# A change to a kernel

A Trainium2 kernel in Tile for eight cores. Each change is traced through the code before it is run; then its result is given, and at the end why.

## The inputs

From the reference program:

~~~python
kernel_name = 'mk_seq_postln_d1_jaxref_r8_c81600'
~~~

The reference program's inputs, by name, type and shape, before any split over the cores:

~~~text
L0_attn_x: bfloat16 [32, 256, 128]
L0_attn_Wq: bfloat16 [512, 128]
L0_attn_Wk: bfloat16 [512, 128]
L0_attn_Wv: bfloat16 [1024, 128]
L0_ffn_w1_w: bfloat16 [512, 128]
L0_ffn_w1_s: bfloat16 [512]
L0_ffn_w2_w: bfloat16 [512, 128]
L0_ffn_w2_s: bfloat16 [512]
L0_ffn_h1_w: bfloat16 [512, 512]
L0_ffn_h1_s: bfloat16 [512]
L0_ffn_h2_w: bfloat16 [512, 512]
L0_ffn_h2_s: bfloat16 [512]
L0_ffn_w3_w: bfloat16 [128, 512]
L0_ffn_w3_s: bfloat16 [128]
~~~

## The kernel

This version passes the check below.

~~~python
from concourse import bass, mybir
from concourse.libnrt import (
    PhysicalAddress,
    get_dma_mask_from_physical,
    logical_to_physical_core_id,
)
from concourse.masks import make_identity
AF = mybir.ActivationFunctionType
ALU = mybir.AluOpType
BF = mybir.dt.bfloat16
F32 = mybir.dt.float32
ET = mybir.EngineType
B, H, EPS = 4, 8, 1e-5
GROUPS = ((0, 1, 2), (3, 4, 5), (6, 7))
BANK = 2048
WARM = 18
ORDER = """
QK_0_0_0/v/0 QK_0_0_3/v/1 QK_0_1_0/s/2 QK_0_1_3/s/3 QK_0_0_1/v/4 FH_0_2/-/ V_0_1_1/v/5 S_1_0/-/6 S_0_0/-/0 V_3_0_1/v/2
QK_0_1_1/v/4 QK_0_0_2/s/3 V_0_1_0/s/5 QK_0_1_2/v/2 V_0_0_0/v/6 QK_1_0_1/v/7 V_1_1_1/s/4 S_0_1/-/0 S_0_2/-/2
QK_1_1_1/v/5 V_0_0_1/s/6 QK_1_1_2/v/4 V_1_1_0/v/7 PP_0_0/-/0 S_0_3/-/4 S_1_2/-/2 PP_0_1/-/6 V_1_0_1/s/0 PP_0_2/-/4
PS_0_0/-/ PS_0_1/-/ PS_0_2/-/ V_2_0_1/s/1 S_1_3/-/2 S_1_1/-/6 V_1_0_0/v/0 V_2_0_0/v/1 QK_1_0_2/v/4 V_3_1_0/s/5
PP_1_2/-/2 PS_0_3/-/ QK_1_1_0/s/0 QK_1_0_0/v/1 S_3_1/-/6 FH_0_1/-/ PP_1_1/-/4 S_2_2/-/2 S_2_1/-/6 V_2_1_0/s/0 LNA_0/-/
PS_1_1/-/ V_3_1_1/v/1 PP_1_0/-/4 PS_1_0/-/ LNB_0/-/ V_2_1_1/s/2 S_2_0/-/6 S_3_0/-/0 PS_1_2/-/ QK_1_0_3/v/3 PP_2_1/-/4
X1T_0/s/2 PS_1_3/-/ PP_2_0/-/6 L0_0_1/-/3,2 V_3_0_0/s/0 QK_1_1_3/s/1 FH_0_0/-/ S_3_2/-/4 LNA_1/-/ FH_0_3/-/ PS_2_0/-/
PP_3_0/-/6 S_3_3/-/0 PP_3_1/-/2 LNB_1/-/ L0_0_0/-/4,5 S_2_3/-/0 FH_1_3/-/ PP_3_2/-/6 HS_3_0/-/2 X1T_1/s/3 PP_2_2/-/0
HS_2_0/-/4 L0_1_1/-/3,5 FH_1_2/-/ HS_3_1/-/ L0_1_0/-/6,7 PS_2_1/-/ HS_3_2/-/ H1_0_1/-/0 FH_1_0/-/ FH_1_1/-/ LNA_3/-/
FLAG/-/ H1_0_0/-/3 HS_2_1/-/ LNA_2/-/ LNB_3/-/ H1_1_0/-/5 FLAGPE/-/3 FLAGV/-/ LNB_2/-/ H1_1_1/-/1 X1T_3/v/5 IF/-/
H2_0_0/-/6 X1T_2/v/7 L0_3_1/-/0,1 H2_0_1/-/2 L0_2_0/-/3,4 L0_2_1/-/5,0 L0_3_0/-/7,2 H2_1_1/-/1 FW3/-/ L3_0/-/3
H2_1_0/-/6 H1_2_1/-/4 L3_1/-/5 LNC_0/-/ H1_2_0/-/2 H1_3_1/-/4 H2_2_1/-/1 H1_3_0/-/2 LNC_1/-/ H2_2_0/-/4 LND_0/-/
H2J_0_1/-/0 H2J_0_0/-/1 L3_2/-/7 H2J_1_1/-/4 H2J_1_0/-/6 L3J_0/-/3 L3J_1/-/4 LND_1/-/ GA_0/-/ LNC_2/-/ LNCJ_0/-/
LNCJ_1/-/ LND_2/-/ GA_1/-/ LNDJ_0/-/ GA_2/-/ LNDJ_1/-/ GA_3/-/
"""
HEADSUM = (4, 4, 1, 0)
def input_shard_spec():
    return {"L0_attn_x": (("core_a", "core_b", "hbm"), None, None)}
def kernel(tc, ins, outs):
    nc = tc.nc
    out = outs[0]
    x = ins["L0_attn_x"]
    with (
        tc.sbuf_pool(name="const", bufs=1) as cp,
        tc.sbuf_pool(name="work", bufs=2) as wp,
        tc.sbuf_pool(name="pt", bufs=6) as pp,
        tc.psum_pool(name="psum", bufs=1) as ps,
    ):
        uid = [0]
        def bank(b, shape, dt=F32):
            uid[0] += 1
            return ps.tile(shape, dt, name=f"ps{uid[0]}", tag=f"ps{uid[0]}", offset=b * BANK)
        xT = cp.tile([128, B, 256], BF, name="xT")
        xn = cp.tile([128, B, 2, 128], BF, name="xn")
        wqn = cp.tile([128, 4, 128], BF, name="wqn")
        wkn = cp.tile([128, 4, 128], BF, name="wkn")
        wqT = cp.tile([128, 512], BF, name="wqT")
        wkT = cp.tile([128, 512], BF, name="wkT")
        wvT = cp.tile([128, 8, 128], BF, name="wvT")
        wr = [cp.tile([128, 512], BF, name="w1r"), cp.tile([128, 512], BF, name="w2r")]
        hr = [cp.tile([128, 4, 512], BF, name="h1r"), cp.tile([128, 4, 512], BF, name="h2r")]
        w3r = cp.tile([128, 4, 128], BF, name="w3r")
        w1T = cp.tile([128, 512], BF, name="w1T")
        w2T = cp.tile([128, 512], BF, name="w2T")
        h1T = cp.tile([128, 4, 512], BF, name="h1T")
        h2T = cp.tile([128, 4, 512], BF, name="h2T")
        w3T = cp.tile([128, 4, 128], BF, name="w3T")
        srow = [cp.tile([128, n], BF, name=f"srow{i}") for i, n in enumerate((512, 512, 512, 512, 128))]
        def dmaT(o, i):
            nc.sync.dma_start(out=o, in_=i, transpose=True)
        nc.sync.dma_start(out=wqn[:], in_=ins["L0_attn_Wq"].rearrange("(p c) d -> p c d", c=4))
        nc.scalar.dma_start(out=wkn[:], in_=ins["L0_attn_Wk"].rearrange("(p c) d -> p c d", c=4))
        dmaT(xT[:, 0:2].rearrange("d b n -> d (b n)"), x[0:2].rearrange("b n d -> (b n) d"))
        dmaT(wvT[:].rearrange("i c d -> i (c d)"), ins["L0_attn_Wv"][:, :])
        dmaT(xT[:, 2:4].rearrange("d b n -> d (b n)"), x[2:4].rearrange("b n d -> (b n) d"))
        ident = cp.tile([128, 128], BF, name="ident")
        make_identity(nc, ident[:])
        kc = cp.tile([128, 4, 2], F32, name="kc")
        nc.gpsimd.memset(kc[:, :, 0:1], EPS)
        nc.gpsimd.memset(kc[:, :, 1:2], -0.5)
        ones = cp.tile([128, 1], BF, name="ones")
        nc.gpsimd.memset(ones[:], 1.0)
        V = cp.tile([128, B, 2, 8, 129], BF, name="V")
        nc.gpsimd.memset(V[:, :, :, :, 128:129].rearrange("p b m h o -> p (b m h) o"), 1.0)
        nc.sync.dma_start(out=xn[:], in_=x.rearrange("b (p j) d -> p b j d", p=128))
        for i, n in enumerate(("w1", "w2", "h1", "h2", "w3")):
            sn = ins[f"L0_ffn_{n}_s"]
            nc.sync.dma_start(out=srow[i][:], in_=sn.rearrange("(a o) -> a o", a=1).to_broadcast([128, sn.shape[0]]))
        dmaT(wr[0][:], ins["L0_ffn_w1_w"][:, :])
        dmaT(wr[1][:], ins["L0_ffn_w2_w"][:, :])
        for i, n in enumerate(("h1", "h2")):
            dmaT(hr[i][:], ins[f"L0_ffn_{n}_w"][:, :])
        dmaT(w3r[:], ins["L0_ffn_w3_w"][:, :])
        g = nc.gpsimd
        def fold_w():
            g.tensor_tensor(out=w1T[:], in0=wr[0][:], in1=srow[0][:], op=ALU.mult)
            g.tensor_tensor(out=w2T[:], in0=wr[1][:], in1=srow[1][:], op=ALU.mult)
        def fold_h(i, ic):
            g.tensor_tensor(out=(h1T, h2T)[i][:, ic, :], in0=hr[i][:, ic, :], in1=srow[2 + i][:], op=ALU.mult)
        def fold_w3():
            g.tensor_tensor(out=w3T[:], in0=w3r[:], in1=srow[4][:].unsqueeze(1).to_broadcast([128, 4, 128]), op=ALU.mult)
        def evac(o, i, eng):
            if eng == "v":
                nc.vector.tensor_copy(out=o, in_=i)
            else:
                nc.scalar.copy(out=o, in_=i)
        QT = cp.tile([128, 4, B, 256], BF, name="QT")
        KT = cp.tile([128, 4, B, 256], BF, name="KT")
        x1 = cp.tile([128, B, 2, 128], BF, name="x1")
        x1T = cp.tile([128, B, 2, 128], BF, name="x1T")
        y = cp.tile([128, B, 2, 128], BF, name="y")
        recv = cp.tile([128, 7, B, 256], BF, name="recv")
        R = cp.tile([128, B, 2, 8, 1], F32, name="R")
        def fl(t):
            return t.rearrange("p b j d -> p (b j) d")
        def fl2(t):
            return t.rearrange("p b j d -> p (b j d)")
        def xq(half):
            return xT[:, 2 * half : 2 * half + 2, :].rearrange("d b (p j) -> d b j p", j=2)
        def xk(half):
            return xT[:, 2 * half : 2 * half + 2, :].rearrange("d b n -> d (b n)")
        def qk1(w, half, c, eng, bk):
            wT, dst = ((wqT, QT), (wkT, KT))[w]
            t = bank(bk, [128, 512])
            nc.tensor.matmul(t[:], lhsT=wT[:, 128 * c : 128 * c + 128], rhs=(xk, xq)[w == 0](half), start=True, stop=True)
            evac(dst[:, c, 2 * half : 2 * half + 2].rearrange("p b n -> p (b n)"), t[:], eng)
        def v1(b, mb, k, eng, bk):
            t = bank(bk, [128, 4, 128])
            nc.tensor.matmul(t[:].rearrange("p c d -> p (c d)"), lhsT=xT[:, b, 128 * mb : 128 * mb + 128],
                             rhs=wvT[:, 4 * k : 4 * k + 4].rearrange("p c d -> p (c d)"), start=True, stop=True)
            evac(V[:, b, mb, 4 * k : 4 * k + 4, 0:128], t[:], eng)
        def ln_stats(srcs):
            n = len(srcs)
            st = wp.tile([128, 4, 6], F32, tag="st", name="st", bufs=4)
            mv = wp.tile([128, 4, 2], F32, tag="mv", name="mv", bufs=4)
            rs = wp.tile([128, 4, 1], F32, tag="rs", name="rs", bufs=4)
            for j in range(n):
                nc.vector.bn_stats(out=st[:, j, :], in_=srcs[j])
            for j in range(n):
                nc.vector.bn_aggr(out=mv[:, j, :], in_=st[:, j, :])
            nc.gpsimd.tensor_tensor(out=rs[:, 0:n], in0=mv[:, 0:n, 1:2], in1=kc[:, 0:n, 0:1], op=ALU.add)
            nc.gpsimd.tensor_tensor(out=rs[:, 0:n], in0=rs[:, 0:n], in1=kc[:, 0:n, 1:2], op=ALU.pow)
            return mv, rs
        def ln_apply(srcs, dsts, mv, rs):
            for j in range(len(srcs)):
                nc.vector.tensor_scalar(out=dsts[j], in0=srcs[j], scalar1=mv[:, j, 0:1], scalar2=rs[:, j],
                                        op0=ALU.subtract, op1=ALU.mult)
        pts, zs, accs, lns = {}, {}, {}, {}
        def scores(b, c, bk):
            t = bank(bk, [128, 2, 2, 256])
            for mb in range(2):
                for hh in range(2):
                    sl = slice(64 * hh, 64 * hh + 64)
                    nc.tensor.matmul(t[:, hh, mb, :], lhsT=KT[sl, c, b, 128 * mb : 128 * mb + 128],
                                     rhs=QT[sl, c, b, :], start=True, stop=True)
            pt = pp.tile([128, 2, 2, 256], BF, tag="pt", name="pt")
            nc.scalar.activation(out=pt[:], in_=t[:], func=AF.Exp)
            pts[b, c] = pt
        def pv(b, gi, bk):
            g = GROUPS[gi]
            n = len(g)
            if b not in zs:
                zs[b] = wp.tile([128, 2, 8, 128], BF, tag="z", name="z", bufs=3)
            t = bank(bk, [128, 2, 512])
            for nb in range(2):
                for s, h in enumerate(g):
                    for mb in range(2):
                        nc.tensor.matmul(t[:, nb, 129 * s : 129 * s + 129],
                                         lhsT=pts[b, h // 2][:, h % 2, mb, 128 * nb : 128 * nb + 128],
                                         rhs=V[:, b, mb, h, :], start=(mb == 0), stop=(mb == 1))
            o = t[:, :, 0 : 129 * n].rearrange("p b (s d) -> p b s d", d=129)
            r = R[:, b, :, g[0] : g[0] + n]
            nc.vector.reciprocal(out=r, in_=o[:, :, :, 128:129])
            nc.vector.tensor_tensor(out=zs[b][:, :, g[0] : g[0] + n, :], in0=o[:, :, :, 0:128],
                                    in1=r.to_broadcast([128, 2, n, 128]), op=ALU.mult)
        zps = {}
        def poolsum(b, i):
            z, g = zs[b], nc.gpsimd
            if HEADSUM[b] == 1:
                if b not in zps:
                    zps[b] = wp.tile([128, 2, 4, 128], BF, tag="zp", name="zp")
                g.tensor_tensor(out=zps[b][:, :, 2 * i : 2 * i + 2], in0=z[:, :, 4 * i : 4 * i + 2], in1=z[:, :, 4 * i + 2 : 4 * i + 4], op=ALU.add)
                return
            if b not in zps:
                zps[b] = wp.tile([128, 2, 4, 128], F32, tag="zq", name="zq")
            q = zps[b]
            if i < 2:
                g.tensor_tensor(out=q[:, :, 2 * i : 2 * i + 2], in0=z[:, :, 4 * i : 4 * i + 2], in1=z[:, :, 4 * i + 2 : 4 * i + 4], op=ALU.add)
            elif i == 2:
                g.tensor_tensor(out=q[:, :, 0:2], in0=q[:, :, 0:2], in1=q[:, :, 2:4], op=ALU.add)
            else:
                a = wp.tile([128, 2, 128], F32, tag="acc", name="acc")
                g.tensor_tensor(out=a[:], in0=q[:, :, 0, :], in1=q[:, :, 1, :], op=ALU.add)
                g.tensor_tensor(out=a[:], in0=a[:], in1=xn[:, b], op=ALU.add)
                accs[b] = a
        def headsum(b, gi, bk=None):
            if gi == 0:
                accs[b] = bank(bk, [128, 2, 128])
                nc.tensor.matmul(accs[b][:], lhsT=ident[:], rhs=xn[:, b], start=True, stop=False)
            if HEADSUM[b] == 1:
                parts, end = [zps[b][:, :, k, :] for k in (2 * gi, 2 * gi + 1)], gi == 1
            else:
                parts, end = [zs[b][:, :, h, :] for h in GROUPS[gi]], gi == 2
            for k, z in enumerate(parts):
                nc.tensor.matmul(accs[b][:], lhsT=ident[:], rhs=z, start=False, stop=(end and k == len(parts) - 1))
        def acc(b):
            return [accs[b][:, j, :] for j in range(2)]
        def ln1_a(b):
            lns[b] = ln_stats(acc(b))
        def ln1_b(b):
            ln_apply(acc(b), [x1[:, b, j, :] for j in range(2)], *lns[b])
        g0 = [wp.tile([128, 4, 512], BF, tag="g0", name=f"g0{i}") for i in range(2)]
        g1 = [wp.tile([128, 4, 512], BF, tag="g1", name=f"g1{i}") for i in range(2)]
        g2 = [wp.tile([128, 4, 512], BF, tag="g2", name=f"g2{i}") for i in range(2)]
        def x1t(b, eng, bk):
            t = bank(bk, [128, 2, 128], BF)
            for j in range(2):
                nc.tensor.transpose(t[:, j, :], x1[:, b, j, :], ident[:])
            evac(x1T[:, b], t[:], eng)
        def l0(b, c, banks):
            rhs = x1T[:, b].rearrange("p j d -> p (j d)")
            ta = bank(banks[0], [128, 2, 256])
            tb = bank(banks[1], [128, 2, 256])
            for t, w in ((ta, w1T), (tb, w2T)):
                for k in range(2):
                    o = 128 * (2 * c + k)
                    nc.tensor.matmul(t[:, k, :], lhsT=w[:, o : o + 128], rhs=rhs, start=True, stop=True)
            th = wp.tile([128, 2, 256], F32, tag="th", name="th", bufs=3)
            nc.scalar.activation(out=th[:], in_=ta[:], func=AF.Tanh, scale=0.5)
            sl = wp.tile([128, 2, 256], F32, tag="sl", name="sl", bufs=3)
            nc.vector.scalar_tensor_tensor(out=sl[:], in0=th[:], scalar=1.0, in1=ta[:], op0=ALU.add, op1=ALU.mult)
            cols = slice(256 * (b % 2), 256 * (b % 2) + 256)
            nc.vector.tensor_tensor(out=g0[b // 2][:, 2 * c : 2 * c + 2, cols], in0=sl[:], in1=tb[:], op=ALU.mult)
        def hidden(src, dst, wT, scale, b, op, bk, lo=0, hi=256):
            cols = slice(256 * (b % 2) + lo, 256 * (b % 2) + hi)
            t = bank(bk, [128, 2, hi - lo])
            for k in range(2):
                o = 128 * (2 * op + k)
                for ic in range(4):
                    nc.tensor.matmul(t[:, k, :], lhsT=wT[:, ic, o : o + 128], rhs=src[b // 2][:, ic, cols],
                                     start=(ic == 0), stop=(ic == 3))
            nc.scalar.activation(out=dst[b // 2][:, 2 * op : 2 * op + 2, cols], in_=t[:], func=AF.Gelu, scale=scale)
        ln2 = {}
        def l3(blocks, bk):
            t = bank(bk, [128, len(blocks), 128])
            for i, (b, j) in enumerate(blocks):
                tb = 2 * (b % 2) + j
                nc.tensor.matmul(t[:, i, :], lhsT=ident[:], rhs=x1[:, b, j, :], start=True, stop=False)
                for ic in range(4):
                    nc.tensor.matmul(t[:, i, :], lhsT=g2[b // 2][:, ic, 128 * tb : 128 * tb + 128],
                                     rhs=w3T[:, ic, :], start=False, stop=(ic == 3))
            srcs = [t[:, i, :] for i in range(len(blocks))]
            ln2[blocks[0]] = [srcs, blocks]
        def ln2_a(key):
            ln2[key].append(ln_stats(ln2[key][0]))
        def ln2_b(key):
            srcs, blocks, mr = ln2[key]
            ln_apply(srcs, [y[:, b, j, :] for b, j in blocks], *mr)
            if key != (3, 0):
                store(key[0])
        def store(b):
            nc.sync.dma_start(out=out[b].rearrange("(p j) d -> p (j d)", p=128),
                              in_=y[:, b].rearrange("p j d -> p (j d)"))
        fi = cp.tile([1, 1], mybir.dt.int32, name="fi")
        f3 = cp.tile([128, 1], BF, name="f3")
        fps = []
        def flag_rows():
            Rf = R[:].rearrange("p a b c o -> p (a b c o)")
            f1 = wp.tile([128, 64], F32, tag="f1", name="f1")
            f2 = wp.tile([128, 64], F32, tag="f2", name="f2")
            nc.vector.tensor_scalar(out=f1[:], in0=Rf, scalar1=1e-24, scalar2=None, op0=ALU.is_ge)
            nc.vector.scalar_tensor_tensor(out=f2[:], in0=Rf, scalar=1e24, in1=f1[:], op0=ALU.is_le, op1=ALU.mult)
            nc.vector.tensor_reduce(out=f3[:], in_=f2[:], axis=mybir.AxisListType.X, op=ALU.min)
        def flag_count(bk):
            fps.append(bank(bk, [1, 1]))
            nc.tensor.matmul(fps[0][:], lhsT=f3[:], rhs=ones[:], start=True, stop=True)
        def flag_value():
            nc.vector.tensor_scalar(out=fi[:], in0=fps[0][:], scalar1=127.5, scalar2=None, op0=ALU.is_lt)
        def exact_attention(b, c, z):
            qs = wp.tile([128, 256], BF, tag="qs", name="qs")
            ks = wp.tile([128, 256], BF, tag="ks", name="ks")
            nc.vector.tensor_copy(out=qs[:], in_=QT[:, bass.ds(c, 1), bass.ds(b, 1), :].rearrange("p c b n -> p (c b n)"))
            nc.vector.tensor_copy(out=ks[:], in_=KT[:, bass.ds(c, 1), bass.ds(b, 1), :].rearrange("p c b n -> p (c b n)"))
            for hh in range(2):
                sl, h = slice(64 * hh, 64 * hh + 64), bass.ds(2 * c + hh, 1)
                for nb in range(2):
                    t = bank(0, [128, 256])
                    nc.tensor.matmul(t[:], lhsT=qs[sl, 128 * nb : 128 * nb + 128], rhs=ks[sl, :], start=True, stop=True)
                    nm = wp.tile([128, 1], F32, tag="nm", name="nm")
                    nc.vector.tensor_reduce(out=nm[:], in_=t[:], axis=mybir.AxisListType.X, op=ALU.max)
                    nc.vector.tensor_scalar(out=nm[:], in0=nm[:], scalar1=-1.0, scalar2=None, op0=ALU.mult)
                    pn = wp.tile([128, 256], BF, tag="pn", name="pn")
                    nc.scalar.activation(out=pn[:], in_=t[:], func=AF.Exp, bias=nm[:, 0:1])
                    tt = bank(1, [128, 2, 128], BF)
                    for mb in range(2):
                        nc.tensor.transpose(tt[:, mb, :], pn[:, 128 * mb : 128 * mb + 128], ident[:])
                    pm = wp.tile([128, 2, 128], BF, tag="pm", name="pm")
                    nc.vector.tensor_copy(out=pm[:], in_=tt[:])
                    o = bank(2, [128, 129])
                    for mb in range(2):
                        nc.tensor.matmul(o[:], lhsT=pm[:, mb, :], rhs=V[:, bass.ds(b, 1), mb, h, :].rearrange("p b h d -> p (b h d)"),
                                         start=(mb == 0), stop=(mb == 1))
                    r = wp.tile([128, 1], F32, tag="rr", name="rr")
                    nc.vector.reciprocal(out=r[:], in_=o[:, 128:129])
                    nc.vector.tensor_scalar(out=z[:, nb, h, :].rearrange("p h d -> p (h d)"), in0=o[:, 0:128], scalar1=r[:, 0:1], scalar2=None, op0=ALU.mult)
        def exact_x1():
            with tc.For_i(0, B, 1) as b:
                z = wp.tile([128, 2, 8, 128], BF, tag="z", name="z", bufs=3)
                with tc.For_i(0, 4, 1) as c:
                    exact_attention(b, c, z)
                a = bank(3, [128, 2, 128])
                nc.tensor.matmul(a[:], lhsT=ident[:], rhs=xn[:, bass.ds(b, 1)].rearrange("p b j d -> p (b j) d"), start=True, stop=False)
                for h in range(H):
                    nc.tensor.matmul(a[:], lhsT=ident[:], rhs=z[:, :, h, :], start=False, stop=(h == H - 1))
                srcs = [a[:, j, :] for j in range(2)]
                ln_apply(srcs, [x1[:, bass.ds(b, 1), j, :].rearrange("p b d -> p (b d)") for j in range(2)], *ln_stats(srcs))
        outv = out.rearrange("(r b) (p j) d -> b p r (j d)", b=B, p=128)
        chunks = ([(0, 2, 0, 256)], [(2, 3, 0, 256)], [(3, 4, 0, 128), (3, 4, 128, 256)])
        def gather(cc, i):
            k, n = ((0, 0), (1, 0), (2, 0), (2, 1))[i]
            b0, b1, c0, c1 = chunks[k][n]
            for arm in tc.SwitchCoreId([ET.Pool, ET.SP]):
                me = arm.logical % 8
                base = arm.logical - me
                p0 = logical_to_physical_core_id(base, arm.node_id_4, trn_type="TRN2")
                if me == 0:
                    if n < len(chunks[k]) - 1:
                        continue
                    if k == 0:
                        cc.wait_entry_barrier(synchronizes=[recv[:]])
                    tot = 0
                    for r in range(1, 8):
                        src = logical_to_physical_core_id(base + r, arm.node_id_4, trn_type="TRN2")
                        tot += len(chunks[k]) * bin(get_dma_mask_from_physical(src, p0)).count("1")
                    cc.wait_inc(cc.sems[k], tot, acquire=[recv[:, :, b, :] for b in range(b0, b1)])
                    for b in range(b0, b1):
                        nc.sync.dma_start(out=outv[b][:, 1:8, :], in_=recv[:, :, b, :])
                else:
                    pa0 = PhysicalAddress.from_phys(p0, node_id=arm.node_id_4)
                    m = get_dma_mask_from_physical(arm.pa.phys, p0)
                    ysrc = y[:].rearrange("p b j d -> p b (j d)")
                    cc.remote_dma(recv[:, me - 1, b0:b1, c0:c1], ysrc[:, b0:b1, c0:c1],
                                  remote_sem=cc.sems[k], pid=pa0.pnc, routing_id=pa0.rid, dma_engine_mask=m)
        with tc.manual_schedule(engines={ET.PE, ET.Activation, ET.DVE, ET.Pool, ET.SP}):
            warm = bank(7, [128, 128])
            for _ in range(WARM):
                nc.tensor.matmul(warm[:], lhsT=ident[:], rhs=ident[:], start=True, stop=True)
            fold_w()
            def wtrans(src, dst, bk):
                t = bank(bk, [128, 8, 128], BF)
                for c in range(4):
                    nc.tensor.transpose(t[:, c, :], src[:, c, :], ident[:])
                d = dst[:].rearrange("d (p c) -> d c p", c=4)
                evac(d[:, :, 0:64], t[:, 0:4, 0:64], "s")
                evac(d[:, :, 64:128], t[:, 0:4, 64:128], "v")
            wtrans(wqn, wqT, 6)
            wtrans(wkn, wkT, 7)
            pieces = {
                "QK": lambda a, e, k: qk1(a[1], a[0], a[2], e, k[0]),
                "V": lambda a, e, k: v1(a[0], a[1], a[2], e, k[0]),
                "S": lambda a, e, k: scores(a[0], a[1], k[0]),
                "PP": lambda a, e, k: pv(a[0], a[1], k[0]),
                "PS": lambda a, e, k: poolsum(a[0], a[1]),
                "HS": lambda a, e, k: headsum(a[0], a[1], *k),
                "LNA": lambda a, e, k: ln1_a(a[0]),
                "LNB": lambda a, e, k: ln1_b(a[0]),
                "FH": lambda a, e, k: fold_h(a[0], a[1]),
                "FW3": lambda a, e, k: fold_w3(),
                "X1T": lambda a, e, k: x1t(a[0], e, k[0]),
                "L0": lambda a, e, k: l0(a[0], a[1], k),
                "H1": lambda a, e, k: hidden(g0, g1, h1T, 0.5, a[0], a[1], k[0]),
                "H2": lambda a, e, k: hidden(g1, g2, h2T, 1.0, a[0], a[1], k[0]),
                "H2J": lambda a, e, k: hidden(g1, g2, h2T, 1.0, 3, a[1], k[0], 128 * a[0], 128 * a[0] + 128),
                "L3": lambda a, e, k: l3([(a[0], 0), (a[0], 1)], k[0]),
                "L3J": lambda a, e, k: l3([(3, a[0])], k[0]),
                "LNC": lambda a, e, k: ln2_a((a[0], 0)),
                "LND": lambda a, e, k: ln2_b((a[0], 0)),
                "LNCJ": lambda a, e, k: ln2_a((3, a[0])),
                "LNDJ": lambda a, e, k: ln2_b((3, a[0])),
                "GA": lambda a, e, k: gather(cc, a[0]),
                "FLAG": lambda a, e, k: flag_rows(),
                "FLAGPE": lambda a, e, k: flag_count(k[0]),
                "FLAGV": lambda a, e, k: flag_value(),
            }
            order = [item.split("/") for item in ORDER.split()]
            order = [(n.split("_")[0], [int(v) for v in n.split("_")[1:]], e, [int(v) for v in k.split(",") if v]) for n, e, k in order]
            cut = [n for n, *_ in order].index("IF")
            for n, a, e, k in order[:cut]:
                pieces[n](a, e, k)
            flag = nc.values_load(fi[0:1, 0:1], min_val=0, max_val=1)
            with tc.collective(replica_groups=[list(range(8))], shared_outs=[recv[:]], sems=len(chunks)) as cc:
                with tc.If(flag > 0, preferred_fallthrough_block=False):
                    exact_x1()
                    for n, a, e, k in order[:cut]:
                        if n in ("X1T", "L0", "H1"):
                            pieces[n](a, e, k)
                for n, a, e, k in order[cut + 1 :]:
                    pieces[n](a, e, k)
~~~

## The check

Each version is built for the chip and then run in the instruction-level simulator with its race detector on. The run must end, and the outputs must be finite and agree with the reference within bounds. A version can fail by a data race, a semaphore race, a deadlock, NaN or inf, wrong values, a read of memory that it has not written, or a refusal by the build. The simulator fills memory that was never written with NaN and refuses most reads of bytes that still belong to an earlier tile. Tile gives a tile its slot at its first write; tiles of one tag take their slots in the order in which the code first writes them, while other ready work may be reordered; a deadlock over slots is found when the kernel is built.

## Change 1, to the kernel above

~~~diff
--- before.py
+++ after.py
@@ -15,20 +15,20 @@
 BANK = 2048
 WARM = 18
 ORDER = """
-QK_0_0_0/v/0 QK_0_0_3/v/1 QK_0_1_0/s/2 QK_0_1_3/s/3 QK_0_0_1/v/4 FH_0_2/-/ V_0_1_1/v/5 S_1_0/-/6 S_0_0/-/0 V_3_0_1/v/2
-QK_0_1_1/v/4 QK_0_0_2/s/3 V_0_1_0/s/5 QK_0_1_2/v/2 V_0_0_0/v/6 QK_1_0_1/v/7 V_1_1_1/s/4 S_0_1/-/0 S_0_2/-/2
-QK_1_1_1/v/5 V_0_0_1/s/6 QK_1_1_2/v/4 V_1_1_0/v/7 PP_0_0/-/0 S_0_3/-/4 S_1_2/-/2 PP_0_1/-/6 V_1_0_1/s/0 PP_0_2/-/4
-PS_0_0/-/ PS_0_1/-/ PS_0_2/-/ V_2_0_1/s/1 S_1_3/-/2 S_1_1/-/6 V_1_0_0/v/0 V_2_0_0/v/1 QK_1_0_2/v/4 V_3_1_0/s/5
-PP_1_2/-/2 PS_0_3/-/ QK_1_1_0/s/0 QK_1_0_0/v/1 S_3_1/-/6 FH_0_1/-/ PP_1_1/-/4 S_2_2/-/2 S_2_1/-/6 V_2_1_0/s/0 LNA_0/-/
-PS_1_1/-/ V_3_1_1/v/1 PP_1_0/-/4 PS_1_0/-/ LNB_0/-/ V_2_1_1/s/2 S_2_0/-/6 S_3_0/-/0 PS_1_2/-/ QK_1_0_3/v/3 PP_2_1/-/4
-X1T_0/s/2 PS_1_3/-/ PP_2_0/-/6 L0_0_1/-/3,2 V_3_0_0/s/0 QK_1_1_3/s/1 FH_0_0/-/ S_3_2/-/4 LNA_1/-/ FH_0_3/-/ PS_2_0/-/
-PP_3_0/-/6 S_3_3/-/0 PP_3_1/-/2 LNB_1/-/ L0_0_0/-/4,5 S_2_3/-/0 FH_1_3/-/ PP_3_2/-/6 HS_3_0/-/2 X1T_1/s/3 PP_2_2/-/0
-HS_2_0/-/4 L0_1_1/-/3,5 FH_1_2/-/ HS_3_1/-/ L0_1_0/-/6,7 PS_2_1/-/ HS_3_2/-/ H1_0_1/-/0 FH_1_0/-/ FH_1_1/-/ LNA_3/-/
-FLAG/-/ H1_0_0/-/3 HS_2_1/-/ LNA_2/-/ LNB_3/-/ H1_1_0/-/5 FLAGPE/-/3 FLAGV/-/ LNB_2/-/ H1_1_1/-/1 X1T_3/v/5 IF/-/
-H2_0_0/-/6 X1T_2/v/7 L0_3_1/-/0,1 H2_0_1/-/2 L0_2_0/-/3,4 L0_2_1/-/5,0 L0_3_0/-/7,2 H2_1_1/-/1 FW3/-/ L3_0/-/3
-H2_1_0/-/6 H1_2_1/-/4 L3_1/-/5 LNC_0/-/ H1_2_0/-/2 H1_3_1/-/4 H2_2_1/-/1 H1_3_0/-/2 LNC_1/-/ H2_2_0/-/4 LND_0/-/
-H2J_0_1/-/0 H2J_0_0/-/1 L3_2/-/7 H2J_1_1/-/4 H2J_1_0/-/6 L3J_0/-/3 L3J_1/-/4 LND_1/-/ GA_0/-/ LNC_2/-/ LNCJ_0/-/
-LNCJ_1/-/ LND_2/-/ GA_1/-/ LNDJ_0/-/ GA_2/-/ LNDJ_1/-/ GA_3/-/
+QK_0_0_0/v/0 QK_0_0_1/s/1 QK_0_1_0/s/2 QK_0_1_1/v/3 QK_0_0_2/s/4 QK_0_1_3/s/5 QK_0_1_2/s/6 V_2_1_0/v/7 V_0_0_0/v/0
+S_0_0/-/2 S_1_1/-/4 V_0_1_1/v/1 QK_0_0_3/v/7 V_0_0_1/s/6 QK_1_1_0/v/0 V_0_1_0/v/1 S_0_1/-/2 S_0_2/-/4 V_1_0_1/v/7
+QK_1_0_0/v/6 V_1_1_1/s/0 QK_1_1_2/v/1 PP_0_0/-/2 S_0_3/-/4 S_1_0/-/6 PP_0_1/-/0 S_1_3/-/4 PP_0_2/-/2 V_1_0_0/s/6
+QK_1_1_1/s/7 FH_0_2/-/ FW_0/-/ QK_1_0_3/v/0 V_1_1_0/v/1 FH_1_1/-/ S_3_0/-/4 S_1_2/-/2 S_2_0/-/6 QK_1_0_1/v/0 FH_1_2/-/
+V_2_1_1/v/1 PS_0_0/-/ PP_1_0/-/4 PS_0_1/-/ PS_0_2/-/ PS_0_3/-/ QK_1_0_2/s/0 FW_1/-/ PP_1_2/-/2 LNA_0/-/ V_2_0_0/s/1
+QK_1_1_3/s/6 V_2_0_1/v/7 S_2_1/-/4 PP_1_1/-/0 S_2_2/-/2 FH_0_3/-/ PS_1_0/-/ LNB_0/-/ S_2_3/-/4 PP_2_0/-/6 V_3_0_0/s/0
+PS_1_1/-/ PP_2_1/-/2 X1T_0/s/1 V_3_1_0/s/4 PS_1_2/-/ PP_2_2/-/6 L0_0_0/-/5,0 V_3_1_1/s/1 PS_1_3/-/ L0_0_1/-/4,2
+PS_2_0/-/ LNA_1/-/ S_3_1/-/6 PS_2_1/-/ FH_0_1/-/ V_3_0_1/s/3 S_3_2/-/0 S_3_3/-/6 PP_3_0/-/4 LNB_1/-/ PP_3_1/-/2
+FH_0_0/-/ HS_2_0/-/0 PP_3_2/-/6 X1T_1/s/1 FH_1_3/-/ FH_1_0/-/ HS_3_0/-/4 HS_2_1/-/ L0_1_0/-/5,1 HS_3_1/-/ HS_3_2/-/
+L0_1_1/-/2,3 LNA_3/-/ LNA_2/-/ H1_0_0/-/6 FLAG/-/ H1_0_1/-/5 H1_1_1/-/1 H1_1_0/-/7 LNB_3/-/ FLAGPE/-/5 FLAGV/-/
+LNB_2/-/ X1T_3/v/1 IF/-/ H2_1_0/-/2 X1T_2/v/3 H2_0_1/-/6 FW3/-/ L0_2_0/-/7,4 L0_2_1/-/5,0 L0_3_1/-/1,6 L0_3_0/-/3,2
+H2_1_1/-/7 H2_0_0/-/4 H1_2_0/-/5 L3_0/-/7 H1_2_1/-/6 L3_1/-/0 H1_3_0/-/1 H2_2_0/-/6 H2_2_1/-/4 H1_3_1/-/1 L3_2/-/6
+H2J_0_1/-/3 LNC_0/-/ LNC_1/-/ H2J_1_1/-/7 LNC_2/-/ LND_0/-/ LND_1/-/ GA_0/-/ H2J_0_0/-/6 LND_2/-/ H2J_1_0/-/5
+L3J_0/-/4 GA_1/-/ LNCJ_0/-/ L3J_1/-/2 LNCJ_1/-/ LNDJ_0/-/ GA_2/-/ LNDJ_1/-/ GA_3/-/
 """
 HEADSUM = (4, 4, 1, 0)
 def input_shard_spec():
@@ -65,11 +65,27 @@
         srow = [cp.tile([128, n], BF, name=f"srow{i}") for i, n in enumerate((512, 512, 512, 512, 128))]
         def dmaT(o, i):
             nc.sync.dma_start(out=o, in_=i, transpose=True)
+        def dma_srow(eng, i):
+            sn = ins[f"L0_ffn_{('w1', 'w2', 'h1', 'h2', 'w3')[i]}_s"]
+            eng.dma_start(out=srow[i][:], in_=sn.rearrange("(a o) -> a o", a=1).to_broadcast([128, sn.shape[0]]))
         nc.sync.dma_start(out=wqn[:], in_=ins["L0_attn_Wq"].rearrange("(p c) d -> p c d", c=4))
         nc.scalar.dma_start(out=wkn[:], in_=ins["L0_attn_Wk"].rearrange("(p c) d -> p c d", c=4))
         dmaT(xT[:, 0:2].rearrange("d b n -> d (b n)"), x[0:2].rearrange("b n d -> (b n) d"))
+        dma_srow(nc.scalar, 2)
         dmaT(wvT[:].rearrange("i c d -> i (c d)"), ins["L0_attn_Wv"][:, :])
+        dma_srow(nc.scalar, 3)
         dmaT(xT[:, 2:4].rearrange("d b n -> d (b n)"), x[2:4].rearrange("b n d -> (b n) d"))
+        nc.scalar.dma_start(out=xn[:, 0:3], in_=x[0:3].rearrange("b (p j) d -> p b j d", p=128))
+        dmaT(hr[0][:], ins["L0_ffn_h1_w"][:, :])
+        dmaT(hr[1][:], ins["L0_ffn_h2_w"][:, :])
+        dmaT(wr[0][:], ins["L0_ffn_w1_w"][:, :])
+        dma_srow(nc.sync, 0)
+        dmaT(wr[1][:], ins["L0_ffn_w2_w"][:, :])
+        dma_srow(nc.sync, 1)
+        dmaT(w3r[:], ins["L0_ffn_w3_w"][:, :])
+        dma_srow(nc.sync, 4)
+        for r in range(2):
+            nc.sync.dma_start(out=xn[64 * r : 64 * r + 64, 3], in_=x[3].rearrange("(j q r) d -> r q j d", j=2, r=2)[r])
         ident = cp.tile([128, 128], BF, name="ident")
         make_identity(nc, ident[:])
         kc = cp.tile([128, 4, 2], F32, name="kc")
@@ -79,19 +95,9 @@
         nc.gpsimd.memset(ones[:], 1.0)
         V = cp.tile([128, B, 2, 8, 129], BF, name="V")
         nc.gpsimd.memset(V[:, :, :, :, 128:129].rearrange("p b m h o -> p (b m h) o"), 1.0)
-        nc.sync.dma_start(out=xn[:], in_=x.rearrange("b (p j) d -> p b j d", p=128))
-        for i, n in enumerate(("w1", "w2", "h1", "h2", "w3")):
-            sn = ins[f"L0_ffn_{n}_s"]
-            nc.sync.dma_start(out=srow[i][:], in_=sn.rearrange("(a o) -> a o", a=1).to_broadcast([128, sn.shape[0]]))
-        dmaT(wr[0][:], ins["L0_ffn_w1_w"][:, :])
-        dmaT(wr[1][:], ins["L0_ffn_w2_w"][:, :])
-        for i, n in enumerate(("h1", "h2")):
-            dmaT(hr[i][:], ins[f"L0_ffn_{n}_w"][:, :])
-        dmaT(w3r[:], ins["L0_ffn_w3_w"][:, :])
         g = nc.gpsimd
-        def fold_w():
-            g.tensor_tensor(out=w1T[:], in0=wr[0][:], in1=srow[0][:], op=ALU.mult)
-            g.tensor_tensor(out=w2T[:], in0=wr[1][:], in1=srow[1][:], op=ALU.mult)
+        def fold_w(i):
+            g.tensor_tensor(out=(w1T, w2T)[i][:], in0=wr[i][:], in1=srow[i][:], op=ALU.mult)
         def fold_h(i, ic):
             g.tensor_tensor(out=(h1T, h2T)[i][:, ic, :], in0=hr[i][:, ic, :], in1=srow[2 + i][:], op=ALU.mult)
         def fold_w3():
@@ -106,27 +112,35 @@
         x1 = cp.tile([128, B, 2, 128], BF, name="x1")
         x1T = cp.tile([128, B, 2, 128], BF, name="x1T")
         y = cp.tile([128, B, 2, 128], BF, name="y")
-        recv = cp.tile([128, 7, B, 256], BF, name="recv")
+        recv = [cp.tile([128, 7, n, 256], BF, name=f"recv{n}") for n in (2, 1)]
+        recv += [cp.tile([64, 7, 2, 128], BF, name=f"recvj{j}") for j in range(2)]
         R = cp.tile([128, B, 2, 8, 1], F32, name="R")
         def fl(t):
             return t.rearrange("p b j d -> p (b j) d")
         def fl2(t):
             return t.rearrange("p b j d -> p (b j d)")
-        def xq(half):
-            return xT[:, 2 * half : 2 * half + 2, :].rearrange("d b (p j) -> d b j p", j=2)
+        def xq(b):
+            if b < 3:
+                return xT[:, b, :].rearrange("d (p j) -> d j p", j=2)
+            return xT[:, b, :].rearrange("d (j q r) -> d j r q", j=2, r=2)
         def xk(half):
             return xT[:, 2 * half : 2 * half + 2, :].rearrange("d b n -> d (b n)")
         def qk1(w, half, c, eng, bk):
             wT, dst = ((wqT, QT), (wkT, KT))[w]
             t = bank(bk, [128, 512])
-            nc.tensor.matmul(t[:], lhsT=wT[:, 128 * c : 128 * c + 128], rhs=(xk, xq)[w == 0](half), start=True, stop=True)
+            lhsT = wT[:, 128 * c : 128 * c + 128]
+            if w == 1:
+                nc.tensor.matmul(t[:], lhsT=lhsT, rhs=xk(half), start=True, stop=True)
+            else:
+                for i in range(2):
+                    nc.tensor.matmul(t[:, 256 * i : 256 * i + 256], lhsT=lhsT, rhs=xq(2 * half + i), start=True, stop=True)
             evac(dst[:, c, 2 * half : 2 * half + 2].rearrange("p b n -> p (b n)"), t[:], eng)
         def v1(b, mb, k, eng, bk):
             t = bank(bk, [128, 4, 128])
             nc.tensor.matmul(t[:].rearrange("p c d -> p (c d)"), lhsT=xT[:, b, 128 * mb : 128 * mb + 128],
                              rhs=wvT[:, 4 * k : 4 * k + 4].rearrange("p c d -> p (c d)"), start=True, stop=True)
             evac(V[:, b, mb, 4 * k : 4 * k + 4, 0:128], t[:], eng)
-        def ln_stats(srcs):
+        def ln_stats(srcs, eps_dve=False):
             n = len(srcs)
             st = wp.tile([128, 4, 6], F32, tag="st", name="st", bufs=4)
             mv = wp.tile([128, 4, 2], F32, tag="mv", name="mv", bufs=4)
@@ -135,7 +149,10 @@
                 nc.vector.bn_stats(out=st[:, j, :], in_=srcs[j])
             for j in range(n):
                 nc.vector.bn_aggr(out=mv[:, j, :], in_=st[:, j, :])
-            nc.gpsimd.tensor_tensor(out=rs[:, 0:n], in0=mv[:, 0:n, 1:2], in1=kc[:, 0:n, 0:1], op=ALU.add)
+            if eps_dve:
+                nc.vector.tensor_scalar(out=rs[:, 0:n], in0=mv[:, 0:n, 1:2], scalar1=EPS, scalar2=None, op0=ALU.add)
+            else:
+                nc.gpsimd.tensor_tensor(out=rs[:, 0:n], in0=mv[:, 0:n, 1:2], in1=kc[:, 0:n, 0:1], op=ALU.add)
             nc.gpsimd.tensor_tensor(out=rs[:, 0:n], in0=rs[:, 0:n], in1=kc[:, 0:n, 1:2], op=ALU.pow)
             return mv, rs
         def ln_apply(srcs, dsts, mv, rs):
@@ -239,25 +256,34 @@
             nc.scalar.activation(out=dst[b // 2][:, 2 * op : 2 * op + 2, cols], in_=t[:], func=AF.Gelu, scale=scale)
         ln2 = {}
         def l3(blocks, bk):
-            t = bank(bk, [128, len(blocks), 128])
+            n = len(blocks)
+            t = bank(bk, [128, n, 128])
             for i, (b, j) in enumerate(blocks):
                 tb = 2 * (b % 2) + j
-                nc.tensor.matmul(t[:, i, :], lhsT=ident[:], rhs=x1[:, b, j, :], start=True, stop=False)
+                if n == 1:
+                    nc.tensor.matmul(t[:, i, :], lhsT=ident[:], rhs=x1[:, b, j, :], start=True, stop=False)
                 for ic in range(4):
                     nc.tensor.matmul(t[:, i, :], lhsT=g2[b // 2][:, ic, 128 * tb : 128 * tb + 128],
-                                     rhs=w3T[:, ic, :], start=False, stop=(ic == 3))
+                                     rhs=w3T[:, ic, :], start=(ic == 0 and n > 1), stop=(ic == 3))
+            ln2[blocks[0]] = [t, blocks]
+        def ln2_a(key):
+            t, blocks = ln2[key]
+            if len(blocks) > 1:
+                r = wp.tile([128, 2, 128], F32, tag="r2", name="r2", bufs=4)
+                nc.vector.tensor_tensor(out=r[:], in0=t[:], in1=x1[:, key[0]], op=ALU.add)
+                t = r
             srcs = [t[:, i, :] for i in range(len(blocks))]
-            ln2[blocks[0]] = [srcs, blocks]
-        def ln2_a(key):
-            ln2[key].append(ln_stats(ln2[key][0]))
+            ln2[key] = [srcs, blocks, ln_stats(srcs, eps_dve=True)]
         def ln2_b(key):
             srcs, blocks, mr = ln2[key]
             ln_apply(srcs, [y[:, b, j, :] for b, j in blocks], *mr)
-            if key != (3, 0):
-                store(key[0])
-        def store(b):
-            nc.sync.dma_start(out=out[b].rearrange("(p j) d -> p (j d)", p=128),
-                              in_=y[:, b].rearrange("p j d -> p (j d)"))
+            if key[0] < 3:
+                nc.sync.dma_start(out=out[key[0]].rearrange("(p j) d -> p (j d)", p=128),
+                                  in_=y[:, key[0]].rearrange("p j d -> p (j d)"))
+            else:
+                o = out[3].rearrange("(j q r) d -> j r q d", j=2, r=2)[key[1]]
+                for r in range(2):
+                    nc.sync.dma_start(out=o[r], in_=y[64 * r : 64 * r + 64, 3, key[1], :])
         fi = cp.tile([1, 1], mybir.dt.int32, name="fi")
         f3 = cp.tile([128, 1], BF, name="f3")
         fps = []
@@ -311,38 +337,46 @@
                     nc.tensor.matmul(a[:], lhsT=ident[:], rhs=z[:, :, h, :], start=False, stop=(h == H - 1))
                 srcs = [a[:, j, :] for j in range(2)]
                 ln_apply(srcs, [x1[:, bass.ds(b, 1), j, :].rearrange("p b d -> p (b d)") for j in range(2)], *ln_stats(srcs))
+        ysrc = y[:].rearrange("p b j d -> p b (j d)")
         outv = out.rearrange("(r b) (p j) d -> b p r (j d)", b=B, p=128)
-        chunks = ([(0, 2, 0, 256)], [(2, 3, 0, 256)], [(3, 4, 0, 128), (3, 4, 128, 256)])
+        outj = out.rearrange("(r b) (j q t) d -> b j q r (t d)", b=B, j=2, t=2)
+        def chunk_sends(i, slot):
+            if i == 0:
+                return [(recv[0][:, slot], ysrc[:, 0:2])]
+            if i == 1:
+                return [(recv[1][:, slot, 0], ysrc[:, 2])]
+            return [(recv[i][:, slot, r], y[64 * r : 64 * r + 64, 3, i - 2, :]) for r in range(2)]
+        def chunk_store(i):
+            if i == 0:
+                for b in range(2):
+                    nc.sync.dma_start(out=outv[b][:, 1:8, :], in_=recv[0][:, :, b, :])
+            elif i == 1:
+                nc.sync.dma_start(out=outv[2][:, 1:8, :], in_=recv[1][:, :, 0, :])
+            else:
+                nc.sync.dma_start(out=outj[3][i - 2][:, 1:8, :], in_=recv[i][:].rearrange("q s r d -> q s (r d)"))
         def gather(cc, i):
-            k, n = ((0, 0), (1, 0), (2, 0), (2, 1))[i]
-            b0, b1, c0, c1 = chunks[k][n]
             for arm in tc.SwitchCoreId([ET.Pool, ET.SP]):
                 me = arm.logical % 8
                 base = arm.logical - me
                 p0 = logical_to_physical_core_id(base, arm.node_id_4, trn_type="TRN2")
                 if me == 0:
-                    if n < len(chunks[k]) - 1:
-                        continue
-                    if k == 0:
-                        cc.wait_entry_barrier(synchronizes=[recv[:]])
+                    if i == 0:
+                        cc.wait_entry_barrier(synchronizes=[t[:] for t in recv])
                     tot = 0
                     for r in range(1, 8):
                         src = logical_to_physical_core_id(base + r, arm.node_id_4, trn_type="TRN2")
-                        tot += len(chunks[k]) * bin(get_dma_mask_from_physical(src, p0)).count("1")
-                    cc.wait_inc(cc.sems[k], tot, acquire=[recv[:, :, b, :] for b in range(b0, b1)])
-                    for b in range(b0, b1):
-                        nc.sync.dma_start(out=outv[b][:, 1:8, :], in_=recv[:, :, b, :])
+                        tot += len(chunk_sends(i, 0)) * bin(get_dma_mask_from_physical(src, p0)).count("1")
+                    cc.wait_inc(cc.sems[i], tot, acquire=[recv[i][:]])
+                    chunk_store(i)
                 else:
                     pa0 = PhysicalAddress.from_phys(p0, node_id=arm.node_id_4)
                     m = get_dma_mask_from_physical(arm.pa.phys, p0)
-                    ysrc = y[:].rearrange("p b j d -> p b (j d)")
-                    cc.remote_dma(recv[:, me - 1, b0:b1, c0:c1], ysrc[:, b0:b1, c0:c1],
-                                  remote_sem=cc.sems[k], pid=pa0.pnc, routing_id=pa0.rid, dma_engine_mask=m)
+                    for dst, src in chunk_sends(i, me - 1):
+                        cc.remote_dma(dst, src, remote_sem=cc.sems[i], pid=pa0.pnc, routing_id=pa0.rid, dma_engine_mask=m)
         with tc.manual_schedule(engines={ET.PE, ET.Activation, ET.DVE, ET.Pool, ET.SP}):
             warm = bank(7, [128, 128])
             for _ in range(WARM):
                 nc.tensor.matmul(warm[:], lhsT=ident[:], rhs=ident[:], start=True, stop=True)
-            fold_w()
             def wtrans(src, dst, bk):
                 t = bank(bk, [128, 8, 128], BF)
                 for c in range(4):
@@ -362,6 +396,7 @@
                 "LNA": lambda a, e, k: ln1_a(a[0]),
                 "LNB": lambda a, e, k: ln1_b(a[0]),
                 "FH": lambda a, e, k: fold_h(a[0], a[1]),
+                "FW": lambda a, e, k: fold_w(a[0]),
                 "FW3": lambda a, e, k: fold_w3(),
                 "X1T": lambda a, e, k: x1t(a[0], e, k[0]),
                 "L0": lambda a, e, k: l0(a[0], a[1], k),
@@ -385,7 +420,7 @@
             for n, a, e, k in order[:cut]:
                 pieces[n](a, e, k)
             flag = nc.values_load(fi[0:1, 0:1], min_val=0, max_val=1)
-            with tc.collective(replica_groups=[list(range(8))], shared_outs=[recv[:]], sems=len(chunks)) as cc:
+            with tc.collective(replica_groups=[list(range(8))], shared_outs=[t[:] for t in recv], sems=4) as cc:
                 with tc.If(flag > 0, preferred_fallthrough_block=False):
                     exact_x1()
                     for n, a, e, k in order[:cut]:
~~~

### Trace

1. Hunks in order.
   - ORDER: new sequence and banks; FW_0 and FW_1 added.
   - Loads: `dma_srow`; `xn` filled in parts, with batch 3 permuted; `hr` before `wr`.
   - `fold_w(i)` is split.
   - `recv` becomes four tiles.
   - `xq(b)` is per batch; `qk1` does two Q matmuls.
   - `ln_stats` gains `eps_dve`.
   - `l3`/`ln2_a`: the residual moves to DVE through tag "r2", bufs 4.
   - `ln2_b`: permuted store for batch 3.
   - `gather`: four semaphores, `chunk_sends`, `chunk_store`.
   - The early `fold_w()` call is removed; "FW" is added to `pieces`; `shared_outs` is a list with `sems=4`.

2. Does the batch 3 permutation agree everywhere? The load `"(j q r) d -> r q j d"` puts token 128j+2q+r at partition 64r+q, slot j. `xq(3)` as `"d (j q r) -> d j r q"` gives Q column 128j+64r+q for the same token. Scores columns `128*nb` then give partition 64r+q with nb=j. Example: j=1, q=3, r=1 is token 135, partition 67, column 195 = 128+67. K and V keep natural order and share it. The exact path reads the same QT and `xn`, so it matches too.

3. Stores. `o = out[3]...[key[1]]` has shape [r, q, d], and `y[64*r:64*r+64, 3, key[1], :]` is [64,128]: token 135 comes from partition 67. Remote: `recv[i][:, slot, r]` is [64,128] and its source is the same y slice. `outj[3][i-2][:, 1:8, :]` is [64,7,256] with the last axis (t d), and recv viewed `"q s (r d)"` has t=r. Source partitions 64..127 go to 0..63, both through dim 0, which a DMA may do. The other chunks are [128,2,256] and [128,256] on both sides.

4. `qk1`: the Q rhs is [128,2,128] or [128,2,2,64], 256 columns into `t[:, 256*i : 256*i+256]`, one 2 KiB bank in all. The second `start=True` clears the bank's written bits. The Trainium skill's PSUM page says only bits are cleared, not data, and half 0 is already complete, so nothing is lost.

5. Producers before consumers, by the new ORDER.
   - S_0_0 follows QK_0_0_0 and QK_0_1_0. S_1_1 follows QK_0_0_1 and QK_0_1_1. S_0_2 follows QK_0_0_2 and QK_0_1_2. S_0_3 follows QK_0_0_3 and QK_0_1_3.
   - S_3_0 and S_2_0 follow QK_1_0_0 and QK_1_1_0. S_2_1 follows QK_1_0_1 and QK_1_1_1. S_2_2 follows QK_1_0_2 and QK_1_1_2. S_2_3 follows QK_1_0_3 and QK_1_1_3.
   - PP_0_0 has V_0_0_0 and V_0_1_0; PP_0_1 also has V_0_0_1 and V_0_1_1. PP_1_2 has V_1_0_1 and V_1_1_1. PP_2_1 has V_2_0_1 and V_2_1_1. PP_3_1 has V_3_0_1 and V_3_1_1.
   - FW_0 and FW_1 precede L0_0_0. FH_0_2, 0_3, 0_1 and 0_0 precede H1_0_0. FH_1_1, 1_2, 1_3 and 1_0 precede H2_1_0. FW3 precedes L3_0.
   - FLAG follows PP_3_2, the last writer of `R`.
   These reads all have writers.

6. Can "pt", six slots, stall? Live tiles: S_0_0, S_1_1, S_0_1, S_0_2 make 4. PP_0_0 leaves 3; S_0_3 and S_1_0 make 5. PP_0_1 frees (0,1) and (0,2), leaving 3. S_1_3 makes 4, PP_0_2 leaves 3. S_3_0, S_1_2 and S_2_0 make 6, exactly full. PP_1_0 frees (1,0): 5. PP_1_2: 4; S_2_1: 5; PP_1_1: 3; S_2_2 and S_2_3: 5. The PP_2 pieces leave 1, and S_3_1..3 make 4. Could strict rotation block the eighth tile, wanting S_1_1's slot? The kernel before the change already took a seventh tile, S_1_3, while its first, S_1_0, awaited PP_1_0. A freed slot is what counts.

7. Tag "z", three slots: PP_3_0 needs z0, last read by PS_0_1, which is earlier. "acc" has two slots for batches 0 and 1. For mv and rs, bufs 4: LNC_0, LNC_1 and LNC_2 hold three before LND_0; LNDJ_0 later sees at most two. "r2" is used three times in four slots.

8. Long-lived PSUM tiles.
   - HS_2_0 holds bank 0 until LNB_2. Until then the pieces use 6-7, 1, 4, 5/1, 2/3, 6, 5, 1, 7 and 5; none is bank 0.
   - HS_3_0 holds bank 4 until LNB_3, and the same list contains no other 4.
   - L3_0 holds 7 until LNC_0; between are 6, 0, 1, 6, 4, 1, 6 and 3.
   - L3_1 holds 0 until LNC_1, untouched.
   - L3_2 holds 6 until LNC_2; H2J_0_0 in 6 comes after.
   - L3J_0 in 4 and L3J_1 in 2 are not reused.
   Scores and pv tiles are 4096 bytes from even banks, so banks 6-7 are the highest. FLAGPE in 5 follows H1_0_1's reader in order, and Tile orders the overlap.

9. `l3`: for n=2, `start=(ic == 0 and n > 1)` opens each column group and ic==3 closes it. Group i=1 starts after group i=0 ended. For n=1 the ident matmul has `start=True` and every w3 matmul False. `ln2_a` adds `t[:]` (one PSUM input) and `x1[:, key[0]]` from SBUF, both [128,2,128], into fp32 `r`. VectorE allows one PSUM tensor input. The residual is added exactly once in both branches.

10. `eps_dve`: `tensor_scalar` with immediate EPS reads mv [128,n,1] and writes rs; the pool pow then uses `kc[..., 1:2]`. Both are SBUF operands, so GpSimd is legal. The value is the same.

11. The If region. It replays X1T, L0 and H1 from before the cut: X1T_0, X1T_1, X1T_3, L0 for b 0 and 1, H1 for b 0 and 1. X1T_2 and L0_2/L0_3 come after the If and read the rewritten `x1`. H2_1_0 is after it as well. All x1-derived data is refreshed.

12. Semaphores. Sends: one DMA for i=0 and i=1, two for i=2 and i=3. The wait is `len(chunk_sends(i, 0))` times the mask bits, summed over r=1..7, on its own `cc.sems[i]`. A full total needs every increment, so no subset can meet it. `acquire=[recv[i][:]]` covers exactly what `chunk_store(i)` reads. GA_0 follows LND_0 and LND_1, GA_1 follows LND_2, GA_2 LNDJ_0, GA_3 LNDJ_1.

13. Could core 0 block the others? Its SP or Pool waits on remote data; the senders wait only for entry of the collective, which core 0 reaches before GA_0. The entry barrier names all four tiles once, at i=0, ahead of every wait. How the builder treats four shared outputs is not printed, though the argument was already a list.

14. Moved loads. `xn[:, 0:3]` on scalar and two 64-partition pieces for batch 3 cover every byte. `srow[2]` and `srow[3]` load from scalar, 0, 1 and 4 from sync; all five are loaded. Transposes all stay on sync, so no second transposing stream arises. Growth: recv 14336 to 17920 bytes, r2 4096 bytes; the whole comes to roughly 178 KB against about 208 KiB usable.

15. Weighing. No failure was found in data order, banks, slots, layout or counts. The riskiest new access is the 64-partition remote write `recv[i][:, slot, r]`. Its shape is matched by `y[64 * r : 64 * r + 64, 3, i - 2, :]` and its count is closed by `tot += len(chunk_sends(i, 0)) * ...`. The remaining doubt lies in unseen builder rules for the four shared tiles. The forecast is a pass.

Verdict before the run: it passes the check (chance of passing: 84 in 100).

### Result

The version passed the check.

## Why change 1 passed

A near version deadlocked:

~~~text
concourse.bass_interp.DeadlockException: Deadlock detected!
Tile r2_1240 (needed by I-1241, InstTensorTensor from kernel.py::273) is waiting for a slot of tag 'r2' (without tag= or offset=, a tile's tag is its name) of pool 'work' (bufs=2); all of that tag's slots are held by r2_1208, r2_1219.
Tile ps134_1962 (needed by I-1963, InstMatmult from kernel.py::254) is waiting for a slot of tag 'ps134' (without tag= or offset=, a tile's tag is its name) of pool 'psum' (bufs=1); live tiles on the bytes of that tag's free slots: ps131_1189.
If the tiles on a line above must be live at the same time, raise bufs= for their tag or give some of them another tag.
[cut]
~~~

From that version to this one:

~~~diff
--- before.py
+++ after.py
@@ -270,5 +270,5 @@
             t, blocks = ln2[key]
             if len(blocks) > 1:
-                r = wp.tile([128, 2, 128], F32, tag="r2", name="r2")
+                r = wp.tile([128, 2, 128], F32, tag="r2", name="r2", bufs=4)
                 nc.vector.tensor_tensor(out=r[:], in0=t[:], in1=x1[:, key[0]], op=ALU.add)
                 t = r
~~~

The easiest place to break was slot supply for the new tag "r2". `ln2_a` writes `r`, and `ln_apply` in `ln2_b` reads it last, so each tile lives from its LNC piece to its LND piece. The new ORDER runs LNC_0, LNC_1 and LNC_2 before LND_0, so three tiles are live at once. `bufs=4` gives four slots.

The near version took the pool's `bufs=2`. Its third add (I-1241) waited while r2_1208 and r2_1219 held both slots. Their last readers, LND_0 and LND_1, stand later in the DVE order that `tc.manual_schedule` fixes, so no slot could come free.

The message's second line is likely the consequence on PE. By bank order ps134 is H2J_0_0 in bank 6, and ps131 is L3_2 in the same bank, whose reader is the blocked add of LNC_2.

The deciding rule comes from the message and the stated Tile behaviour: a tile takes a slot at its first write, and tiles of a tag that are live together need that many slots. The kernel before the change had no "r2"; its statistics and apply read PSUM directly. What the simulator passed is not run on a chip.

The trace in hindsight. The forecast was right. Step 7 decided it: "r2" is used "three times in four slots", and the same step counts three LNC pieces before LND_0. The near run confirms that two slots fail. Step 8 also placed H2J_0_0 after LNC_2 in bank 6, the pair in the message's second line.

Step 13 is false as to Pool in "Its SP or Pool waits on remote data": `cc.wait_inc` without `block_collective=True` executes nothing and does not hold Pool. The later accesses of `recv[i]`, here the stores on SP, wait.

The result settles the doubt left in steps 13 and 15: the builder accepts four shared tiles. Step 6 rested on the order of the earlier kernel, which does take a seventh "pt" tile before PP_1_0.

To carry over. When a fixed-order kernel gains a tile written in one piece and last read in a later one on the same engine, count how many of the tag's tiles the order keeps live at once, at the most over the whole order, and compare that with the tag's `bufs`, not the number of slots the pool has by default.
